# A change to a kernel

A Trainium2 kernel in raw Bass for eight cores. Each change is traced through the code before it is run; then its result is given, and at the end why.

## The inputs

The reference program's inputs, by name, type and shape, before any split over the cores:

~~~text
L0_attn_x: float32 [8, 2048, 1024]
L0_attn_time_decay: float32 [1024]
L0_attn_time_first: float32 [1024]
L0_attn_time_mix_k: float32 [1, 1, 1024]
L0_attn_time_mix_v: float32 [1, 1, 1024]
L0_attn_time_mix_r: float32 [1, 1, 1024]
L0_attn_W_k: float32 [1024, 1024]
L0_attn_W_v: float32 [1024, 1024]
L0_attn_W_r: float32 [1024, 1024]
L0_attn_W_o: float32 [1024, 1024]
L0_ffn_wqkv: float32 [2, 1024, 1536]
L0_ffn_q_scale: float32 [2, 64]
L0_ffn_k_scale: float32 [2, 64]
L0_ffn_wo: float32 [2, 512, 1024]
L0_ffn_ln_g: float32 [2, 1024]
L0_ffn_ln_b: float32 [2, 1024]
L0_ffn_w1: float32 [2, 1024, 5460]
L0_ffn_b1: float32 [2, 5460]
L0_ffn_w2: float32 [2, 2730, 1024]
L0_ffn_b2: float32 [2, 1024]
~~~

## The kernel

This version passes the check below. Parts that the changes do not touch are left out, as marked.

~~~python
import math
import numpy as np
from contextlib import ExitStack
import concourse.bass as bass
import concourse.mybir as mybir
from concourse.bass_utils import run_bass_kernel_spmd
F32 = mybir.dt.float32
BF16 = mybir.dt.bfloat16
AF = mybir.ActivationFunctionType
ALU = mybir.AluOpType
AX = mybir.AxisListType
T = 2048
# ... lines 13 to 19 left out
NJ = 22
NSLOT = 44
WIN = 512
FT = 512
NF = T // FT
NT = T // 128
NPS = 4 * NF
# ... lines 27 to 74 left out
        self.sem = sem
# ... lines 76 to 83 left out
    def at(self, *name):
        return self.table.get(name, 1) if self.dry else self.table[name]
# ... lines 86 to 92 left out
def build(nc):
# ... lines 94 to 105 left out
    wrT_h = dt("wrT", [D, D], "ExternalInput")
    woT_h = dt("woT", [D, D], "ExternalInput")
    wqkv_h = dt("wqkv", [2, D, 1536], "ExternalInput")
    wof_h = dt("wof", [2, INNER, D], "ExternalInput")
    w1i_h = dt("w1i", [2, D, NSLOT * 128], "ExternalInput")
    w2p_h = dt("w2p", [2, NJ * 128, D], "ExternalInput")
    x1_h = nc.dram_tensor("x1", [T, D], BF16).ap()
    ya_h = dt("ya", [T + 1, D])
    yb_h = dt("yb", [T + 1, D])
    b2r_h = dt("b2r", [2, D], "ExternalInput")
    es = ExitStack()
    with es:
        sem = lambda nm: es.enter_context(nc.semaphore(nm))
        pe_done, dve_done, act_done, pool_done = (
            Done(sem("pe_done")), Done(sem("dve_done")),
            Done(sem("act_done")), Done(sem("pool_done")))
        ENGINES = (pe_done, dve_done, act_done, pool_done)
        smw_in, cbf_in, zero_out = sem("smw_in"), sem("cbf_in"), sem("zero_out")
        wk_in, wv_in, wr_in = ([sem(f"{nm}{h}_in") for h in range(2)]
                               for nm in ("wk", "wv", "wr"))
        wo_in = sem("wo_in")
        xa_in = [sem(f"xa{k}_in") for k in range(2)]
        xb_in = [sem(f"xb{k}_in") for k in range(2)]
# ... lines 129 to 134 stand in the diff
        rot_in = [[sem(f"rot{l}{k}_in") for k in range(2)] for l in range(2)]
        qks_in = [sem(f"qks{l}_in") for l in range(2)]
        w1_in = [[sem(f"w1_{l}g{g}_in") for g in range(6)] for l in range(2)]
        w2_in = [sem(f"w2_{l}_in") for l in range(2)]
        b2_in = [sem(f"b2_{l}_in") for l in range(2)]
        yl_in = [[sem(f"yl{l}{k}_in") for k in range(2)] for l in range(2)]
        ys_in = [[sem(f"ys{l}{k}_in") for k in range(3)] for l in range(2)]
        yf_out = [[sem(f"yf{l}{k}_out") for k in range(3)] for l in range(2)]
        x1_in = [sem(f"x1_{k}_in") for k in range(2)]
        sb = lambda nm, shp, dty: es.enter_context(nc.sbuf_tensor(nm, shp, dty))
        ncres = sum(cbf_off[nm][1] for nm in cbf_res)
        CBF = sb("CBF", [128, ncres], BF16)
        SMW = sb("SMW", [128, SMALL_COLS], F32)
        def cbf(nm, r0=0, r1=128):
            o, w = cbf_off[nm]
            return CBF[r0:r1, o:o + w]
        def smw(nm):
            o, w = SMALL_OFF[nm]
            return SMW[:, o:o + w]
        front = ExitStack()
        fsb = lambda nm, shp, dty: front.enter_context(
            nc.sbuf_tensor(nm, shp, dty))
        WK = fsb("WK", [128, CH, D], BF16)
# ... lines 158 to 199 left out
        class Attn:
# ... lines 201 to 220 left out
                self.T2 = asb("T2", [128, 2, 1024], F32)
                self.SQ = asb("SQ", [128, 1024], F32)
                self.QKB = asb("QKB", [128, 2, 1024], BF16)
                self.YT = asb("YT", [128, 4, D], BF16)
                self.HQ = asb("HQ", [128, 2, CH, 128], BF16)
                self.RT = asb("RT", [128, 2, 4, 256], F32)
                self.QKS = asb("QKS", [128, 256], F32)
                asb("YRGAP", [128, YRGAP], F32)
                self.YR = asb("YR", [128, 3, D], F32)
                self.PS = pa.enter_context(
                    nc.psum_tensor(f"psa_l{l}", [128, 4096], F32))
                pa.close()
            def bank(self, b):
                return self.PS[:, 512 * b:512 * b + 512]
            def slot(self, hp):
                return 1536 if hp == 3 else 0
            def score(self, hp):
                return self.PS[:, self.slot(hp):self.slot(hp) + 1280]
            def spare(self, hp):
                o = self.slot(hp) + 1280
                return self.PS[:, o:o + 256].bitcast(BF16)
            def qkv(self, n, i):
                return self.bank(i if n == 0 else 3 + i)
# ... lines 244 to 250 stand in the diff
                return self.bank(6).bitcast(BF16)
            def o(self):
                return self.bank(7)
        class Ffn:
            def __init__(self, l):
                pb = ExitStack()
                bsb = lambda nm, shp, dty: pb.enter_context(
                    nc.sbuf_tensor(nm + f"_l{l}", shp, dty))
                self.W1G = [None] * 6
                for g in (4, 5, 0, 1, 2, 3):
                    self.W1G[g] = bsb(f"W1G{g}", [128, CH, 1024 if g < 5 else 512], BF16)
                self.W2P = bsb("W2P", [128, NJ, 1024], BF16)
                self.HACT = bsb("HACT", [128, NJ, FT], BF16)
                self.HB = bsb("HB", [128, CH, FT], BF16)
                self.ZN = bsb("ZN", [128, 4, D], BF16)
                self.YL = bsb("YL", [128, 2, D], F32)
                self.YS = bsb("YS", [128, 3, D], F32)
                self.B2 = bsb("B2B", [128, D], F32)
                self.GE = bsb("GE", [128, 2, FT], BF16)
                self.X1 = bsb("X1T", [128, 2, D], BF16)
                self.BS = bsb("BS", [128, 4, 12], F32)
                self.MV = bsb("MV", [128, 4, 4], F32)
                ps = lambda nm, w, dty: pb.enter_context(
# ... lines 274 to 370 left out
                if 0 <= ps - 5 < NT:
                    out_pe(pe, ps - 5)
        def window(n):
            ch = []
            for kk in range(5):
                c = n - 4 + kk
                if c < 0:
                    continue
                mask = "maskA" if kk == 0 else "maskB" if kk == 4 else None
                ch.append((c % RING, mask))
            return ch
        def hq_pe(pe, l, n):
            R = A[l]
            pe.wait_ge(yt_in[l][n % 4], 32 * (n // 4 + 1))
            for c in range(CH):
                i = pe.transpose(R.hqt(n)[:, c * 128:c * 128 + 128],
                                 R.YT[:, n % 4, c * 128:c * 128 + 128], cbf("ident"))
            i.then_inc(pe_done.sem, pe_done.tick("ht", l, n))
        def hq_half(pe, l, n, half):
            R = A[l]
            pe.wait_ge(yt_in[l][n % 4], 32 * (n // 4 + 1))
            qk_tr(pe, R.spare(1 + half), R.YT[:, n % 4, 512 * half:512 * half + 512])
        def qkv_pe(pe, l, n, w):
# ... lines 394 to 399 stand in the diff
                elif n > 2:
                    pe.wait_ge(act_done.sem, act_done.at("ex", l, n - 3, 3, 1))
            for kc in range(CH):
                i = pe.matmul(R.qkv(n, w), R.HQ[:, n % 2, kc, :],
                              R.WQKV[:, kc, 512 * w:512 * w + 512],
                              start=(kc == 0), stop=(kc == CH - 1))
            i.then_inc(pe_done.sem, pe_done.tick("g" + "qkv"[w], l, n))
        def qk_tr(pe, dst, src):
            for c in range(4):
                i = pe.transpose(dst[:, c * 128:c * 128 + 128],
                                 src[:, c * 128:c * 128 + 128], cbf("ident"))
            return i
        def score_pe(pe, l, n, hp):
            R = A[l]
            S = R.score(hp)
            ch = window(n)
            if hp == 0:
                pe.wait_ge(act_done.sem, act_done.at("kr", l, n))
                pe.wait_ge(act_done.sem, act_done.at("qz", l, n))
                if n:
                    pe.wait_ge(act_done.sem, act_done.at("ex", l, n - 1, 2, 1))
                    if n + 2 < NT:
                        pe.wait_ge(dve_done.sem, dve_done.at("hq", l, n + 2, 1))
# ... lines 423 to 482 left out
                    pe.wait_ge(dve_done.sem, dve_done.at("on", l, n - 1))
# ... lines 484 to 490 left out
                hh = 2 * hp + h
                for kk in range(len(ch)):
                    i = pe.matmul(R.o()[:, hh * 64:hh * 64 + 64],
                                  R.PTB[:, hp % 2, h, kk * 128:kk * 128 + 128],
                                  R.VR[:, ch[kk][0], hh * 64:hh * 64 + 64],
                                  start=(kk == 0), stop=(kk == len(ch) - 1))
            i.then_inc(pe_done.sem, pe_done.tick("pv", l, n, hp))
        def ot_pe(pe, l, n):
            R = A[l]
            pe.wait_ge(dve_done.sem, dve_done.at("on", l, n))
            pe.wait_ge(dve_done.sem, dve_done.at("pt", l, n + 1, 0, 1) if n + 1 < NT
                       else dve_done.at("pt", l, n, 3, 1))
            qk_tr(pe, R.ptr()[:, 0:512], R.OTK[:, n % 2, :]
                  ).then_inc(pe_done.sem, pe_done.tick("ot", l, n))
        def qkt_pe(pe, l, n):
            R = A[l]
            if n + 1 < NT:
                pe.wait_ge(act_done.sem, act_done.at("vr", l, n + 1))
            else:
                pe.wait_ge(act_done.sem, act_done.at("ex", l, n - 2, 3, 1))
            pe.wait_ge(pool_done.sem, pool_done.at("qn", l, n))
            qk_tr(pe, R.qkt()[:, 0:512], R.QKB[:, n % 2, 0:512])
            qk_tr(pe, R.qkt()[:, 512:1024], R.QKB[:, n % 2, 512:1024]
                  ).then_inc(pe_done.sem, pe_done.tick("qkt", l, n))
# ... lines 515 to 520 stand in the diff
                    pe.wait_ge(act_done.sem, act_done.at("sq", l, n + 3, 0))
                else:
                    pe.wait_ge(act_done.sem, act_done.at("ex", l, n if n + 1 == NT else n, 3, 1))
            for kc in range(4):
                i = pe.matmul(R.wo(half), R.OF[:, n % 2, kc, :],
                              R.WOF[:, kc, half * 512:half * 512 + 512],
                              start=(kc == 0), stop=(kc == 3))
            i.then_inc(pe_done.sem, pe_done.tick("wo", l, n, half))
        def attn_pe(pe, l):
            R = A[l]
            for n in range(3):
                if l == 0:
                    if n == 0:
# ... lines 534 to 544 stand in the diff
            qk_tr(pe, R.ptr()[:, 0:512], R.QKB[:, 0, 0:512])
            qk_tr(pe, R.ptr()[:, 512:1024], R.QKB[:, 0, 512:1024]
                  ).then_inc(pe_done.sem, pe_done.tick("qkt", l, 0))
            score_pe(pe, l, 0, 0)
            for n in range(NT):
                ahead = n + 2 < NT
                if ahead:
                    qkv_pe(pe, l, n + 2, 0)
                if n:
                    pv_pe(pe, l, n - 1, 3)
                ptr_pe(pe, l, n, 0, 0)
                ptr_pe(pe, l, n, 0, 1)
                score_pe(pe, l, n, 1)
                if ahead:
                    qkv_pe(pe, l, n + 2, 1)
                if n:
                    ot_pe(pe, l, n - 1)
                if ahead:
                    qkv_pe(pe, l, n + 2, 2)
                pv_pe(pe, l, n, 0)
                ptr_pe(pe, l, n, 1, 0)
                if n:
                    wo_pe(pe, l, n - 1, 0)
                if n + 1 < NT:
# ... lines 569 to 589 left out
        def tp(l, fb, p, half):
            if fb:
                return F[l].TP[half][:]
            return A[l].bank((0, 1, 2, 5)[2 * p + half]).bitcast(BF16)
# ... lines 594 to 611 left out
        def ffn_pe(pe, l):
            R = F[l]
            for fb in range(NF):
                pe.wait_ge(dve_done.sem, dve_done.at("hb", l, fb, 1, 1))
                for j in range(NJ):
                    jp = j % 2
                    if fb == 0 and j == 1:
                        pe.wait_ge(dve_done.sem, dve_done.at("ya", l, NT - 1, 1))
                    if fb == 0 and j % 4 == 0:
                        pe.wait_ge(w1_in[l][j // 4], 16)
                    if fb or j >= 2:
                        pe.wait_ge(dve_done.sem,
                                   dve_done.at("hact", l, fb, j - 2) if j >= 2
                                   else dve_done.at("hact", l, fb - 1, NJ - 2 + j))
                    for bank, s_ in ((R.BG[jp], 2 * j + 1), (R.BA[jp], 2 * j)):
                        for kc in range(CH):
                            i = pe.matmul(bank[:],
                                          R.W1G[j // 4][:, kc, s_ % 8 * 128:
                                                        s_ % 8 * 128 + 128],
                                          R.HB[:, kc, :], start=(kc == 0),
                                          stop=(kc == CH - 1))
                        i.then_inc(pe_done.sem,
                                   pe_done.tick("w1g" if s_ % 2 else "w1a", l, fb, j))
# ... lines 635 to 640 stand in the diff
                            pe.wait_ge(dve_done.sem, dve_done.at("hact", l, fb, NJ - 3))
                            if fb:
                                pe.wait_ge(dve_done.sem, dve_done.at("ys", l, fb - 1, 3, 0))
                        elif fb or tc:
                            pe.wait_ge(dve_done.sem,
                                       dve_done.at("ys", l, fb, tc - 1, half) if tc
                                       else dve_done.at("ys", l, fb - 1, 3, 1))
                        for j in range(NJ):
                            if first and j >= NJ - 2:
                                pe.wait_ge(dve_done.sem, dve_done.at("hact", l, fb, j))
                            i = pe.matmul(R.BY[half][:],
                                          R.HACT[:, j, tc * 128:tc * 128 + 128],
                                          R.W2P[:, j, half * 512:half * 512 + 512],
                                          start=(j == 0), stop=(j == NJ - 1))
                        i.then_inc(pe_done.sem, pe_done.tick("w2", l, fb, tc, half))
                    if tc < 2 and fb + 1 < NF:
                        zt_pe(pe, l, fb + 1, tc)
        def stats_v(v, BS, MV, srcs, *name):
            for h in range(2):
                if dve_done.n:
                    v.wait_ge(dve_done.sem, dve_done.n)
                v.bn_stats(BS[:, 6 * h:6 * h + 6], srcs[h]
                           ).then_inc(dve_done.sem, dve_done.tick())
# ... lines 664 to 827 left out
                    if 0 <= g < NT:
                        z_v(v, g)
                    mix_v(v, 1, ps // 4 + 1)
                    mix_v(v, 2, ps // 4 + 1)
        def hq_v(v, l, n):
            R = A[l]
            v.wait_ge(pe_done.sem, pe_done.at("ht", l, n))
            if n >= 2:
                v.wait_ge(pe_done.sem, pe_done.at("gv", l, n - 2))
            v.tensor_copy(R.HQ[:, n % 2, :, :],
                          R.hqt(n).rearrange("p (c n) -> p c n", c=8)
                          ).then_inc(dve_done.sem, dve_done.tick("hq", l, n, 1))
        def hqh_v(v, l, n, half):
            R = A[l]
            v.wait_ge(pe_done.sem, pe_done.at("s", l, n - 3, 1 + half))
            v.tensor_copy(R.HQ[:, n % 2, 4 * half:4 * half + 4, :],
                          R.spare(1 + half).rearrange("p (c n) -> p c n", c=4)
                          ).then_inc(dve_done.sem, dve_done.tick("hq", l, n, half))
        def rope_v(v, l, n, w):
            R = A[l]
            p = n % 2
            qk = R.qkv(n, w).rearrange("p (h d) -> p h d", h=8)
            t1 = R.T1[:, p, 512 * w:512 * w + 512].rearrange("p (h d) -> p h d", h=8)
            t2 = R.T2[:, p, 512 * w:512 * w + 512].rearrange("p (h d) -> p h d", h=8)
# ... lines 852 to 857 stand in the diff
            v.wait_ge(act_done.sem, act_done.at("sq", l, n, w))
            v.tensor_tensor(t1, qk, rt[:, 0, w].unsqueeze(1).to_broadcast([128, 8, 64]),
                            ALU.mult).then_inc(dve_done.sem, dve_done.tick())
            v.tensor_tensor(t2[:, :, 0:32], qk[:, :, 32:64],
                            rt[:, 1, w, 0:32].unsqueeze(1).to_broadcast([128, 8, 32]),
                            ALU.mult).then_inc(dve_done.sem, dve_done.tick())
            v.tensor_tensor(t2[:, :, 32:64], qk[:, :, 0:32],
                            rt[:, 1, w, 32:64].unsqueeze(1).to_broadcast([128, 8, 32]),
                            ALU.mult).then_inc(dve_done.sem, dve_done.tick("t2", l, n, w))
        def ss_v(v, l, n):
            R = A[l]
            v.wait_ge(act_done.sem, act_done.at("sq", l, n, 1))
            if n >= 2:
                v.wait_ge(act_done.sem, act_done.at("rn", l, n - 2))
            v.reduce_sum(R.SS[:, n % 2, :], R.SQ[:].rearrange("p (h d) -> p h d", h=16),
                         axis=AX.X).then_inc(dve_done.sem, dve_done.tick("sr", l, n))
            v.wait_ge(dve_done.sem, dve_done.at("sr", l, n))
            v.tensor_scalar_max(R.SS[:, n % 2, :], R.SS[:, n % 2, :], 1e-24
                                ).then_inc(dve_done.sem, dve_done.tick("ss", l, n))
        def max_v(v, l, n, hp):
            R = A[l]
            u = 4 * n + hp
            nk = 128 * len(window(n))
            v.wait_ge(pe_done.sem, pe_done.at("s", l, n, hp))
# ... lines 882 to 895 left out
            v.tensor_copy(R.PTB[:, u % 2, 1, 0:nk], R.ptr()[:, 0:nk]
                          ).then_inc(dve_done.sem, dve_done.tick("pt", l, n, hp, 1))
        def on_v(v, l, n):
            R = A[l]
            v.wait_ge(act_done.sem, act_done.at("ex", l, n, 3, 1))
            if n >= 2:
                v.wait_ge(dve_done.sem, dve_done.at("on", l, n - 2))
            v.reciprocal(R.RC[:, n % 2, :], R.SM[:, n % 2, :]
                         ).then_inc(dve_done.sem, dve_done.tick("rc", l, n))
            v.wait_ge(pe_done.sem, pe_done.at("pv", l, n, 3))
            v.wait_ge(dve_done.sem, dve_done.at("rc", l, n))
            v.tensor_tensor(R.OTK[:, n % 2, :].rearrange("p (h d) -> p h d", h=8),
                            R.o().rearrange("p (h d) -> p h d", h=8),
                            R.RC[:, n % 2, :].unsqueeze(2).to_broadcast([128, 8, 64]),
                            ALU.mult
                            ).then_inc(dve_done.sem, dve_done.tick("on", l, n))
        def ya_v(v, l, n, half):
            R = A[l]
            if half == 0:
                v.wait_ge(yr_in[l][n % 3], 16 * (n // 3 + 1))
            v.wait_ge(pe_done.sem, pe_done.at("wo", l, n, half))
            yr = R.YR[:, n % 3, half * 512:half * 512 + 512]
            v.tensor_tensor(yr, yr, R.wo(half), ALU.add
# ... lines 919 to 925 stand in the diff
                    ss_v(v, l, n)
            max_v(v, l, 0, 0)
            for n in range(NT):
                ahead = n + 2 < NT
                if n:
                    on_v(v, l, n - 1)
                pt_v(v, l, n, 0)
                if ahead:
                    rope_v(v, l, n + 2, 0)
                max_v(v, l, n, 1)
                if n + 3 < NT:
                    hqh_v(v, l, n + 3, 0)
                if ahead:
                    rope_v(v, l, n + 2, 1)
                else:
                    zs_v(v, l, 0, n + 2 - NT)
                if n:
                    ya_v(v, l, n - 1, 0)
                max_v(v, l, n, 2)
                if n + 3 < NT:
                    hqh_v(v, l, n + 3, 1)
                pt_v(v, l, n, 1)
                if n:
# ... lines 949 to 1002 left out
        def ffn_v(v, l):
            R = F[l]
            for fb in range(NF):
                for j in range(NJ):
                    jp = j % 2
                    v.wait_ge(pe_done.sem, pe_done.at("w1a", l, fb, j))
                    v.wait_ge(act_done.sem, act_done.at("gelu", l, fb, j))
                    v.wait_ge(dve_done.sem, dve_done.n)
                    v.scalar_tensor_tensor(R.HACT[:, j, :], R.BA[jp][:],
                                           smw(f"b1i{l}")[:, 2 * j:2 * j + 1],
                                           R.GE[:, jp, :], ALU.add, ALU.mult
                                           ).then_inc(dve_done.sem,
                                                      dve_done.tick("hact", l, fb, j))
                    if fb + 1 < NF and j in (7, 15):
                        zs_v(v, l, fb + 1, j // 8)
                    if fb + 1 < NF and j in (9, 17):
                        zn_v(v, l, fb + 1, j // 8 - 1)
                for tc in range(4):
                    n = 4 * fb + tc
                    for half in range(2):
                        v.wait_ge(pe_done.sem, pe_done.at("w2", l, fb, tc, half))
                        v.wait_ge(pool_done.sem, pool_done.at("yb2", l, n))
                        v.wait_ge(dve_done.sem, dve_done.n)
                        ys = R.YS[:, n % 3, half * 512:half * 512 + 512]
# ... lines 1027 to 1032 stand in the diff
                        hb_v(v, l, fb + 1, tc)
                    if l == 1:
                        v.wait_ge(act_done.sem, act_done.at("fr", n))
                        v.wait_ge(dve_done.sem, dve_done.n)
                        v.tensor_scalar(R.YS[:, n % 3, :], R.YS[:, n % 3, :],
                                        R.MV[:, 2 + n % 2, 0:1],
                                        R.MV[:, 2 + n % 2, 2:3],
                                        ALU.subtract, ALU.mult
                                        ).then_inc(dve_done.sem,
                                                   dve_done.tick("fn", n))
        def rstd1_s(s, MV, ready, *name):
            s.wait_ge(dve_done.sem, ready)
            s.activation(MV[:, 2:3], MV[:, 1:2], AF.Ln, bias=smw("eps")
                         ).then_inc(act_done.sem, act_done.tick())
            s.wait_ge(act_done.sem, act_done.n)
            s.activation(MV[:, 2:3], MV[:, 2:3], AF.Exp, scale=-0.5
                         ).then_inc(act_done.sem, act_done.tick(*name))
        def h_s(s, t):
            rstd1_s(s, MV1[:, t, :], dve_done.at("m1", t), "r1", t)
            s.wait_ge(pool_done.sem, pool_done.at("n1", t))
            if t >= 2:
                s.wait_ge(pe_done.sem, pe_done.at("tr", t - 2))
            s.activation(HT[:, t % 2, :], XA[:, t % 2, :], AF.Identity,
                         bias=MV1[:, t, 3:4], scale=MV1[:, t, 2:3]
# ... lines 1057 to 1151 left out
                last = p == 3 and ps + 1 < NPS
                if ps < NPS:
                    vr_s(s, ps)
                    sg_s(s, ps)
                if 0 <= g < NT:
                    rstd1_s(s, MV2[:, g % 2, :], dve_done.at("m2", g), "r2", g)
                if ps < NPS:
                    e_s(s, ps)
                if last:
                    sc_s(s, 0, ps // 4 + 1)
                if ps + 5 < NT:
                    ht_s(s, ps + 5)
                if ps + 6 < NT:
                    h_s(s, ps + 6)
                if 0 <= g < NT and not last:
                    y0_s(s, g)
                if ps < NPS:
                    rq_s(s, ps)
                if last:
                    if 0 <= g < NT:
                        y0_s(s, g)
                    sc_s(s, 1, ps // 4 + 1)
                    sc_s(s, 2, ps // 4 + 1)
# ... lines 1175 to 1180 stand in the diff
                         ).then_inc(act_done.sem, act_done.tick("sq", l, n, w))
        def vr_s2(s, l, n):
            R = A[l]
            s.wait_ge(pe_done.sem, pe_done.at("gv", l, n))
            s.activation(R.VR[:, n % RING, :], R.qkv(n, 2), AF.Copy
                         ).then_inc(act_done.sem, act_done.tick("vr", l, n))
        def rn_s(s, l, n):
            R = A[l]
            s.wait_ge(dve_done.sem, dve_done.at("ss", l, n))
            if n >= 4:
                s.wait_ge(pool_done.sem, pool_done.at("qn", l, n - 4))
            s.activation(R.RN[:, n % 4, :], R.SS[:, n % 2, :], AF.Ln
                         ).then_inc(act_done.sem, act_done.tick("ln", l, n))
            s.wait_ge(act_done.sem, act_done.at("ln", l, n))
            s.activation(R.RN[:, n % 4, :], R.RN[:, n % 4, :], AF.Exp, scale=-0.5
                         ).then_inc(act_done.sem, act_done.tick("rn", l, n))
        def qk_src(l, n, o):
            src = (A[l].qkt() if n else A[l].ptr())[:, o:o + 512]
            return src.rearrange("p (c n) -> p c n", c=4)
        def qz_s(s, l, n):
            R = A[l]
            s.wait_ge(pe_done.sem, pe_done.at("qkt", l, n))
            for h in range(2):
# ... lines 1204 to 1292 left out
        def ffn_s(s, l):
            R = F[l]
            for fb in range(NF):
                for j in range(NJ):
                    jp = j % 2
                    s.wait_ge(pe_done.sem, pe_done.at("w1g", l, fb, j))
                    if fb or j >= 2:
                        s.wait_ge(dve_done.sem,
                                  dve_done.at("hact", l, fb, j - 2) if j >= 2
                                  else dve_done.at("hact", l, fb - 1, NJ - 2 + j))
                    s.wait_ge(act_done.sem, act_done.n)
                    s.activation(R.GE[:, jp, :], R.BG[jp][:], AF.Gelu,
                                 bias=smw(f"b1i{l}")[:, 2 * j + 1:2 * j + 2]
                                 ).then_inc(act_done.sem,
                                            act_done.tick("gelu", l, fb, j))
                    if fb + 1 < NF and j in (7, 15):
# ... lines 1309 to 1361 left out
        def front_g(g):
# ... lines 1363 to 1380 left out
            for ps in range(NPS + 6):
# ... lines 1382 to 1392 left out
                    g.tensor_copy(H[:, b % 2, :, 1:2], H[:, 1 - b % 2, :, FT + 1:FT + 2]
                                  ).then_inc(pool_done.sem, pool_done.tick("hc", b))
                if ps + 6 < NT:
                    n1_g(g, ps + 6)
                if 0 <= q < NT:
                    n3_g(g, q)
                if ps < NPS:
                    carry2_g(g, ps)
                elif ps == NPS:
                    g.wait_ge(pe_done.sem, pe_done.at("r", NPS - 1, 1))
                    g.wait_ge(dve_done.sem, dve_done.at("mix", 2, NF - 1))
                    wa_g(g, 0)
                elif ps == NPS + 1:
                    g.wait_ge(dve_done.sem, dve_done.at("wk", NPS - 1))
                    g.wait_ge(act_done.sem, act_done.at("rq", NPS - 1))
                    yt_g(g, 0, 0)
                    yt_g(g, 0, 1)
                elif ps <= NPS + 3:
                    yt_g(g, 0, ps - NPS)
        def wait_stores(e, sems, n):
            for k in range(len(sems)):
                uses = (n - k + len(sems) - 1) // len(sems)
                if uses > 0:
# ... lines 1416 to 1422 stand in the diff
            if l == 0:
                wof_g(g, 0)
        def yt_g(g, l, n):
            R = A[l]
            r0 = n * 128
            if l == 0:
                g.wait_ge(y0_out[n % 2], 16 * (n // 2 + 1))
                if n:
# ... lines 1431 to 1436 stand in the diff
            g.dma_start(out=R.YT[:, n % 4, 0:512], in_=ya_h[r0 + 1:r0 + 129, 0:512]
                        ).then_inc(yt_in[l][n % 4], 16)
            g.dma_start(out=R.YT[:, n % 4, 512:1024], in_=ya_h[r0:r0 + 128, 512:1024]
                        ).then_inc(yt_in[l][n % 4], 16)
        def rt_g(g, l, fb):
            R = A[l]
            g.wait_ge(rot_in[l][fb % 2], 16 * (fb // 2 + 1))
            if fb == 0:
                g.wait_ge(qks_in[l], 16)
            rt = R.RT[:, fb % 2, :, :]
            g.tensor_tensor(rt, rt, R.QKS[:].unsqueeze(1).to_broadcast([128, 4, 256]),
                            ALU.mult
                            ).then_inc(pool_done.sem, pool_done.tick("rt", l, fb))
        def qkb_g(g, l, n):
            R = A[l]
            p = n % 2
            for w in range(2):
                ws = slice(512 * w, 512 * w + 512)
                g.wait_ge(dve_done.sem, dve_done.at("t2", l, n, w))
                g.tensor_tensor(R.T1[:, p, ws], R.T1[:, p, ws], R.T2[:, p, ws], ALU.add
                                ).then_inc(pool_done.sem, pool_done.tick("ka", l, n, w))
        def qkn_g(g, l, n):
            R = A[l]
            p = n % 2
            g.wait_ge(act_done.sem, act_done.at("rn", l, n))
            g.wait_ge(pool_done.sem, pool_done.at("ka", l, n, 1))
            if n >= 2:
                g.wait_ge(pe_done.sem, pe_done.at("qkt", l, n - 2))
            g.tensor_tensor(R.QKB[:, p, :].rearrange("p (h d) -> p h d", h=16),
                            R.T1[:, p, :].rearrange("p (h d) -> p h d", h=16),
                            R.RN[:, n % 4, :].unsqueeze(2).to_broadcast([128, 16, 64]),
                            ALU.mult
                            ).then_inc(pool_done.sem, pool_done.tick("qn", l, n))
# ... lines 1470 to 1480 stand in the diff
                g.memset(R.QZ[64 - 64 * h:128 - 64 * h, h, :, :, :], 0.0
                         ).then_inc(pool_done.sem, pool_done.tick("qz", l, h))
                g.wait_ge(pool_done.sem, pool_done.at("qz", l, h))
            rt_g(g, l, 0)
            for n in range(2):
                qkb_g(g, l, n)
                qkn_g(g, l, n)
            for n in range(4, 7):
                yt_g(g, l, n)
            for n in range(NT):
                if n % 4 == 1 and n + 4 < NT:
                    rt_g(g, l, n // 4 + 1)
                if n + 2 < NT:
                    qkb_g(g, l, n + 2)
                if n + 7 < NT:
                    yt_g(g, l, n + 7)
                if n + 2 < NT:
                    qkn_g(g, l, n + 2)
                if n in (2, 5, 8, 11):
                    w1_g(g, l, n // 3)
            g.wait_ge(pe_done.sem, pe_done.at("gv", l, NT - 1))
            w1_g(g, l, 4)
            w1_g(g, l, 5)
        def w1_g(g, l, i):
            je = min(4 * i + 4, NJ)
# ... lines 1506 to 1509 left out
        def yb2_g(g, l, n):
            R = F[l]
            g.wait_ge(ys_in[l][n % 3], 16 * (n // 3 + 1))
            g.tensor_tensor(R.YS[:, n % 3, :], R.YS[:, n % 3, :], R.B2[:], ALU.add
                            ).then_inc(pool_done.sem, pool_done.tick("yb2", l, n))
# ... lines 1515 to 1521 left out
        def ffn_g(g, l):
# ... lines 1523 to 1525 left out
            for jj in range(0, NJ, 4):
                je = min(jj + 4, NJ)
# ... lines 1528 to 1532 left out
            for n in range(4 * NF):
                if l == 0 and n == 4 * NF - 4:
                    g.wait_ge(pe_done.sem, pe_done.at("w1a", 0, NF - 1, NJ - 1))
# ... lines 1536 to 1538 left out
                if n + 2 < 4 * NF:
                    yb2_g(g, l, n + 2)
            if l == 1:
                fo_g(g, 4 * NF - 1)
# ... lines 1543 to 1552 left out
        def front_y(y):
# ... lines 1554 to 1561 left out
            for ps in range(NPS + 6):
# ... lines 1563 to 1574 left out
                if ps == NPS + 1:
                    y.wait_ge(dve_done.sem, dve_done.at("wk", NPS - 1))
                    y.wait_ge(act_done.sem, act_done.at("rq", NPS - 1))
                    tables_y(y, 0)
        def yr_y(y, l, n):
            if l == 0:
                y.wait_ge(y0_out[n % 2], 16 * (n // 2 + 1))
            if n >= 3:
                y.wait_ge(ya_out[l][n % 3], 16 * (n // 3))
            y.dma_start(out=A[l].YR[:, n % 3, :],
                        in_=ya_h[1 + n * 128:1 + n * 128 + 128, :]
                        ).then_inc(yr_in[l][n % 3], 16)
        def rt_y(y, l, fb):
            if fb >= 2:
                y.wait_ge(dve_done.sem, dve_done.at("t2", l, 4 * fb - 5, 1))
            y.dma_start(out=A[l].RT[:, fb % 2, :, :],
                        in_=rot_h[fb * FT:fb * FT + FT, :]
                        .rearrange("(t p) c -> p t c", p=128)
                        ).then_inc(rot_in[l][fb % 2], 16)
        def tables_y(y, l):
            y.dma_start(out=A[l].QKS[:], in_=qks_h[l:l + 1, :].to_broadcast([128, 256])
                        ).then_inc(qks_in[l], 16)
            rt_y(y, l, 0)
            rt_y(y, l, 1)
        def attn_y(y, l):
            R = A[l]
# ... lines 1601 to 1607 stand in the diff
                if n % 4 == 3 and n // 4 + 2 < NF:
                    rt_y(y, l, n // 4 + 2)
                if n == NT - 3:
                    yl_y(y, l, 0, 0, 2)
                elif n == NT - 2:
                    yl_y(y, l, 0, 2, 4)
                y.wait_ge(dve_done.sem, dve_done.at("ya", l, n, 1))
                y.dma_start(out=yb_h[1 + n * 128:1 + n * 128 + 128, :],
                            in_=R.YR[:, n % 3, :]
                            ).then_inc(ya_out[l][n % 3], 16)
                if n + 3 < NT:
                    yr_y(y, l, n + 3)
        def yl_y(y, l, fb, t0=0, t1=4):
            R = F[l]
            for tc in range(t0, t1):
                n = 4 * fb + tc
                r0 = n * 128
                if n == 0:
                    y.wait_ge(zero_out, 32)
                    y.wait_ge(dve_done.sem, dve_done.at("t2", l, NT - 1, 1))
                if fb == 0:
                    y.wait_ge(ya_out[l][n % 3], 16 * (n // 3 + 1))
                if n >= 2:
                    y.wait_ge(dve_done.sem, dve_done.at(
# ... lines 1632 to 1638 left out
        def ys_y(y, l, n):
            R = F[l]
            if n >= 3:
                y.wait_ge(yf_out[l][n % 3], 16 * (n // 3))
            y.dma_start(out=R.YS[:, n % 3, :], in_=yb_h[1 + n * 128:1 + n * 128 + 128, :]
                        ).then_inc(ys_in[l][n % 3], 16)
            if l == 1:
                if n >= 2:
                    y.wait_ge(pool_done.sem, pool_done.at("fo", n - 2))
                y.dma_start(out=R.X1[:, n % 2, :], in_=x1_h[n * 128:n * 128 + 128, :]
                            ).then_inc(x1_in[n % 2], 16)
        def ffn_y(y, l):
            R = F[l]
            y.wait_ge(pe_done.sem, pe_done.at("wo", l, NT - 1, 1))
            wait_stores(y, ya_out[l], 4 * NF)
            y.dma_start(out=R.B2[:], in_=b2r_h[l:l + 1, :].to_broadcast([128, D])
                        ).then_inc(b2_in[l], 16)
            ys_y(y, l, 0)
            ys_y(y, l, 1)
            for fb in range(NF):
                if fb + 1 < NF:
                    yl_y(y, l, fb + 1)
                for tc in range(4):
                    n = 4 * fb + tc
                    if n + 2 < 4 * NF:
                        ys_y(y, l, n + 2)
                    if l == 0:
                        y.wait_ge(dve_done.sem, dve_done.at("ys", l, fb, tc, 1))
# ... lines 1667 to 1672 stand in the diff
                                    in_=R.YS[:, n % 3, :]
                                    ).then_inc(yf_out[l][n % 3], 16)
            if l == 1:
                wait_stores(y, yf_out[1], 4 * NF)
        def tensor_program(pe):
            rwkv_pe(pe)
            for l in range(2):
                attn_pe(pe, l)
                ffn_pe(pe, l)
        def vector_program(v):
            rwkv_v(v)
            for l in range(2):
                attn_v(v, l)
                ffn_v(v, l)
        def scalar_program(s):
            rwkv_s(s)
            for l in range(2):
                attn_s(s, l)
                ffn_s(s, l)
        def gpsimd_program(g):
            front_g(g)
            for l in range(2):
                attn_g(g, l)
# ... lines 1696 to 1727 left out
def _small_params(inp):
# ... lines 1729 to 1739 left out
    for l in range(2):
# ... lines 1741 to 1744 left out
        for j in range(NJ):
# ... lines 1746 to 1751 left out
def _prep_weights(inp):
# ... lines 1753 to 1762 left out
    d["wof"] = np.ascontiguousarray(inp["L0_ffn_wo"], np.float32)
    w1 = inp["L0_ffn_w1"]
    w1i = np.zeros((2, D, NSLOT, 128), np.float32)
    for j in range(NJ):
# ... lines 1767 to 1770 left out
    w2 = inp["L0_ffn_w2"]
    w2p = np.zeros((2, NJ * 128, D), np.float32)
    w2p[:, :HID, :] = w2
# ... lines 1774 to 1794 left out
~~~

## The check

Each version is built for the chip and then run in the instruction-level simulator with its race detector on. The run must end, and the outputs must be finite and agree with the reference within bounds. A version can fail by a data race, a semaphore race, a deadlock, NaN or inf, wrong values, a read of memory that it has not written, or a refusal by the build. The simulator fills memory that was never written with NaN and refuses most reads of bytes that still belong to an earlier tile.

## Change 1, to the kernel above

~~~diff
--- before.py
+++ after.py
@@ -129,6 +129,7 @@
         x1_out = [sem(f"x1_{k}_out") for k in range(2)]
         y0_out = [sem(f"y0_{k}_out") for k in range(2)]
         wa_in = [sem(f"wa{l}_in") for l in range(2)]
+        wof_in = [sem(f"wof{l}_in") for l in range(2)]
         yt_in = [[sem(f"yt{l}{k}_in") for k in range(4)] for l in range(2)]
         yr_in = [[sem(f"yr{l}{k}_in") for k in range(3)] for l in range(2)]
         ya_out = [[sem(f"ya{l}{k}_out") for k in range(3)] for l in range(2)]
@@ -244,7 +245,7 @@
             def wo(self, half):
                 return self.bank(3 + half)
             def hqt(self, n):
-                return self.bank((2, 5, 7)[n]).bitcast(BF16)
+                return self.bank((2, 6, 7)[n]).bitcast(BF16)
             def qkt(self):
                 return self.bank(5).bitcast(BF16)
             def ptr(self):
@@ -394,6 +395,9 @@
             R = A[l]
             if w == 0:
                 pe.wait_ge(dve_done.sem, dve_done.at("hq", l, n, 1))
+                if n == 1 and l:
+                    pe.wait_ge(act_done.sem, act_done.at("gelu", 0, NF - 1, NJ - 1))
+                    pe.wait_ge(dve_done.sem, dve_done.at("ys", 0, NF - 1, 3, 1))
                 if n == 2:
                     pe.wait_ge(dve_done.sem, dve_done.at("t2", l, 1, 1))
                     pe.wait_ge(act_done.sem, act_done.at("sq", l, 1, 0))
@@ -515,6 +519,8 @@
         def wo_pe(pe, l, n, half):
             R = A[l]
             if half == 0:
+                if n == 0:
+                    pe.wait_ge(wof_in[l], 16)
                 pe.wait_ge(act_done.sem, act_done.at("of", l, n))
                 if n + 3 < NT:
                     pe.wait_ge(dve_done.sem, dve_done.at("t2", l, n + 3, 1))
@@ -534,11 +540,12 @@
                         pe.wait_ge(dve_done.sem, dve_done.at("dd", NPS - 1))
                     elif n == 1:
                         pe.wait_ge(act_done.sem, act_done.at("rg", NPS - 1, 1))
+                        pe.wait_ge(dve_done.sem, dve_done.at("z", NT - 2, 1))
                     else:
                         pe.wait_ge(dve_done.sem, dve_done.at("z", NT - 1, 1))
-                hq_pe(pe, l, n)
-            pe.wait_ge(wa_in[l], 32)
-            for n in range(2):
+                    hq_pe(pe, l, n)
+            pe.wait_ge(wa_in[l], 16)
+            for n in range(l, 2):
                 for w in range(3):
                     qkv_pe(pe, l, n, w)
             pe.wait_ge(pool_done.sem, pool_done.at("qn", l, 0))
@@ -635,6 +642,13 @@
                 if fb == 0:
                     pe.wait_ge(w2_in[l], 96)
                 for tc in range(4):
+                    if l == 0 and fb == NF - 1 and tc == 3:
+                        pe.wait_ge(act_done.sem, act_done.at("gelu", 0, fb, NJ - 2))
+                        for n in range(3):
+                            hq_pe(pe, 1, n)
+                        pe.wait_ge(wa_in[1], 16)
+                        for w in range(3):
+                            qkv_pe(pe, 1, 0, w)
                     for half in range(2):
                         first = tc == 0 and half == 0
                         if first:
@@ -852,6 +866,8 @@
             rt = R.RT[:, n // 4 % 2, n % 4, :].rearrange("p (s w d) -> p s w d", s=2, w=2)
             v.wait_ge(pe_done.sem, pe_done.at("g" + "qkv"[w], l, n))
             if w == 0:
+                if l and n == 0:
+                    v.wait_ge(pe_done.sem, pe_done.at("w2", 0, NF - 1, 3, 1))
                 v.wait_ge(pool_done.sem, pool_done.at("rt", l, n // 4))
                 if n >= 2:
                     v.wait_ge(pool_done.sem, pool_done.at("qn", l, n - 2))
@@ -919,7 +935,8 @@
                             ).then_inc(dve_done.sem, dve_done.tick("ya", l, n, half))
         def attn_v(v, l):
             for n in range(3):
-                hq_v(v, l, n)
+                if l == 0 or n == 2:
+                    hq_v(v, l, n)
                 if n < 2:
                     rope_v(v, l, n, 0)
                     rope_v(v, l, n, 1)
@@ -1027,6 +1044,9 @@
                         v.tensor_tensor(ys, ys, R.BY[half][:], ALU.add
                                         ).then_inc(dve_done.sem,
                                                    dve_done.tick("ys", l, fb, tc, half))
+                    if l == 0 and fb == NF - 1 and tc == 2:
+                        hq_v(v, 1, 0)
+                        hq_v(v, 1, 1)
                     if l == 1:
                         lnstat_v(v, R, R.YS[:, n % 3, :], 2 + n % 2, "fv", n)
                     if tc < 2 and fb + 1 < NF:
@@ -1175,6 +1195,8 @@
         def sq_s(s, l, n, w):
             R = A[l]
             s.wait_ge(pe_done.sem, pe_done.at("g" + "qkv"[w], l, n))
+            if l and n == 0 and w == 0:
+                s.wait_ge(pe_done.sem, pe_done.at("w2", 0, NF - 1, 3, 1))
             if n and w == 0:
                 s.wait_ge(dve_done.sem, dve_done.at("sr", l, n - 1))
             s.activation(R.SQ[:, 512 * w:512 * w + 512], R.qkv(n, w), AF.Square
@@ -1416,7 +1438,7 @@
                     e.wait_ge(sems[k], 16 * uses)
         def wof_g(g, l):
             g.dma_start(out=A[l].WOF[:], in_=wof_h[l].rearrange("(kc p) o -> p kc o", p=128)
-                        ).then_inc(wa_in[l], 16)
+                        ).then_inc(wof_in[l], 16)
         def wa_g(g, l):
             g.dma_start(out=A[l].WQKV[:], in_=wqkv_h[l].rearrange("(c p) o -> p c o", p=128)
                         ).then_inc(wa_in[l], 16)
@@ -1431,6 +1453,10 @@
                     g.wait_ge(y0_out[(n - 1) % 2], 16 * ((n - 1) // 2 + 1))
                 else:
                     g.wait_ge(zero_out, 32)
+            else:
+                g.wait_ge(yf_out[0][n % 3], 16 * (n // 3 + 1))
+                if n:
+                    g.wait_ge(yf_out[0][(n - 1) % 3], 16 * ((n - 1) // 3 + 1))
             if n >= 4:
                 g.wait_ge(pe_done.sem, pe_done.at("s", l, n - 7, 2) if n >= 7
                           else pe_done.at("ht", l, n - 4))
@@ -1470,11 +1496,11 @@
         def attn_g(g, l):
             R = A[l]
             if l:
-                g.wait_ge(pe_done.sem, pe_done.at("w2", 0, NF - 1, 3, 1))
-                wait_stores(g, yf_out[0], 4 * NF)
-                wof_g(g, 1)
                 for n in range(4):
                     yt_g(g, l, n)
+                g.wait_ge(pe_done.sem, pe_done.at("w2", 0, NF - 1, 3, 1))
+                wof_g(g, 1)
+                g.wait_ge(pool_done.sem, pool_done.at("yb2", 0, NT - 1))
             else:
                 g.wait_ge(pool_done.sem, pool_done.at("n3", NT - 1))
             for h in range(2):
@@ -1601,7 +1627,6 @@
             if l:
                 y.wait_ge(pe_done.sem, pe_done.at("w2", 0, NF - 1, 3, 1))
                 wait_stores(y, yf_out[0], 4 * NF)
-                tables_y(y, 1)
             for n in range(3):
                 yr_y(y, l, n)
             for n in range(NT):
@@ -1667,6 +1692,9 @@
                         y.dma_start(out=ya_h[1 + n * 128:1 + n * 128 + 128, :],
                                     in_=R.YS[:, n % 3, :]
                                     ).then_inc(yf_out[l][n % 3], 16)
+                        if n == 4 * NF - 4:
+                            y.wait_ge(pe_done.sem, pe_done.at("w1a", 0, NF - 1, NJ - 1))
+                            tables_y(y, 1)
                     else:
                         y.wait_ge(pool_done.sem, pool_done.at("fo", n))
                         y.dma_start(out=out_h[n * 128:n * 128 + 128, :],
~~~

### Trace

1. Hunks, in order.
   - New semaphores `wof_in`.
   - `hqt(1)` moves from bank 5 to bank 6.
   - `qkv_pe` gains two waits for `n == 1 and l`.
   - `wo_pe` waits on `wof_in[l]`.
   - `attn_pe` adds a `z` wait, keeps `hq_pe` for l = 0 only, takes `wa_in` at 16 and starts `qkv_pe` at n = l.
   - `ffn_pe` runs `hq_pe(1, 0..2)` and `qkv_pe(1, 0, w)` before the last tc.
   - `rope_v` and `sq_s` gain a w2 wait.
   - `attn_v` and `ffn_v` move `hq_v(1, 0)` and `hq_v(1, 1)`.
   - `wof_g` increments `wof_in`. `yt_g` waits per tile on `yf_out[0]`.
   - `attn_g` issues `yt_g` before the w2 wait and drops `wait_stores`.
   - `tables_y(1)` moves into `ffn_y`.

2. Semaphore counts. `wa_g` and `wof_g` both added 16 to `wa_in`, total 32. Now `wa_in[l]` reaches 16 from WQKV and `wof_in[l]` reaches 16 from WOF. PE waits 16 for each, before `qkv_pe` and before `wo_pe(0, 0)`. For l = 1 the wait on `wa_in[1]` moves into `ffn_pe` and is repeated in `attn_pe`. Each semaphore has one DMA, so 16 means fully landed. The `wa_g(1)` call is not in the printed part of `attn_g`; it must lie in lines 1536-1538 or nearby, which are left out.

3. Is the token order of `yt_g(1, n)` covered without `wait_stores`? Tile n reads ya rows n*128+1..n*128+128 and n*128..n*128+127. The stores of tile n write rows 1+n*128 on.
   - n = 0: `yf_out[0][0] >= 16`; row 0 was covered by the same queue's earlier `zero_out` wait.
   - n = 3: slot 0 at 32, and slot 2 at 16 for tile 2.
   - n = 15: slot 0 at 96 (tiles 0, 3, 6, 9, 12, 15 make six), and tile 14 in slot 2 at 80.

   Could two stores of one slot be in flight and fill the count together? `ys_y` for n >= 3 waits `yf_out[l][n % 3]` at `16 * (n // 3)` before reloading that slot, and store n follows the add on that load. One store per slot is in flight, so the count is exact.

4. Does the new order deadlock? Last fb, n = 12..15.
   - SP stores 12, then waits `w1a(0, NF-1, 21)`. That matmul precedes w2 of tc 0, so it is already met. Then `tables_y(1)`, and `ys_y(15)`, which needs store 12 (slot 0 at 80).
   - Pool finishes `yb2(15)`, which needs only that load, then `yt_g(1, 0..3)`, whose stores are old.
   - PE at tc 3 waits gelu 20, `yt_in[1][0..2] >= 32` and `wa_in[1] >= 16`. None depends on PE's later work.
   - DVE, after `ys(…, 2, 1)`, runs `hq_v(1, 0)` on `ht(1, 0)`, which PE has issued by then. `qkv_pe(1, 0, 0)` waits `hq(1, 0, 1)`, which DVE produces next.

   PE then does w2 of tc 3 on `ys(…, 2, half)`, placed earlier on DVE. No cycle appears.

5. PSUM under the early work. The FFN bank order is left out. The waits indicate it: at fb 0 the j = 1 wait on `ya` protects an attention `wo` bank (3 or 4), and `tp` for fb 0 uses 0, 1, 2, 5. `hqt(0)` is bank 2, `hqt(1)` 6, `hqt(2)` 7; `qkv(0, w)` takes banks 0, 1, 2 and `qkv(1, w)` takes 3, 4, 5.

   Does bank 0, 1 or 2 still have a reader at tc 3? PE waited `hact(NJ-1)` at tc 0, and each hact waits its gelu, so BA and BG are drained in both parities. TP was read by hb, which PE awaited at the head of the fb through `hb(l, fb, 1, 1)`. Only BY is live. The added wait on `ys(0, NF-1, 3, 1)` stands before `qkv(1, 0)`, which places BY among banks 3-5. Moving `hqt(1)` off bank 5 agrees with that. A BY in 0-2 would collide, but no printed line shows one.

6. Bank reuse inside attention. `qkv(0, 2)` overwrites bank 2, which held `hqt(0)`; PE waited `hq(l, 0, 1)` at w == 0. `ptr()` is bank 6, now also `hqt(1)`. The first `qk_tr` into `ptr()` comes after `qkv_pe(l, 1, 0)`, which waits `hq(l, 1, 1)`, so the copy out is done. Bank 7 is `o()`. Its first pv comes after `qkv_pe(l, 2, 0)`, whose `hq(l, 2, 1)` wait closes it.

7. Layer 0, bank 6. `hq_pe(0, 1)` now follows `z(NT-2, 1)`, while `hq_pe(0, 2)` into bank 7 follows `z(NT-1, 1)`. Is bank 6 still read by `z(NT-1, 0)`? That would be so if the front used one bank per half; if banks alternate by tile, tile 14 in 6 and tile 15 in 7, the wait is exact. `out_pe` and `z_v` are left out, so this stays unproved. The printed pair of waits fits tile parity.

8. SBUF of the early writes. YT, HQ, RT and QKS of layer 1 are written while w2 runs. FFN sizes per partition: W1G 88 KiB, W2P 44, HACT 22, then HB 8, ZN 8, YL 8 and YS 12. W2P, HACT and YS are live at tc 3; HB, ZN and YL are dead after `w1a(0, NF-1, 21)`. YT, HQ, RT and QKS take 8 + 4 + 8 + 1 = 21 KiB against those 24 KiB. `yl_y` waits on the last `t2` before loading YL, which agrees with RT lying under YL. YRGAP and lines 201-220 are left out, so the exact offset cannot be formed.

   Ordering for the dead region: Pool waits that w1a inside `ffn_g` at n = 12, ahead of `yt_g`; SP waits it before `tables_y`; DVE's HQ copy follows `ht`, which follows w1a on PE.

9. Other early users. T1 and T2 are first written by `rope_v(1, 0, 0)`, which now waits `w2(0, NF-1, 3, 1)`. SQ is written by `sq_s` with the same wait, and later ACT writes stand behind it. Pool's QZ and WOF writes still follow its own w2 wait. The dropped `wait_stores` protected YS as a store source; YR keeps that wait on SP, and QZ and WOF come after w2 and the yb2 wait.

10. HQ slots. `hq_v(1, 2)` stays in `attn_v` after the ropes of n = 0 and 1, and waits `gv(1, 0)` before slot 0. `qkv_pe(1, 1, w)` uses slot 1, filled in `ffn_v`. Here every `ht`, `hq`, `gv` and `w2` name has one tick, and PE's order ht, g, w2 matches the waits.

11. Weighing. No printed line yields a certain fault; deadlock, counts and bank reuse close. The riskiest new access is the early `yt_g`/`hq_v` traffic under the running w2, closed for HB, ZN and YL by the wait on `w1a(0, NF-1, NJ-1)`. What remains is the hidden layout, and the `z(NT-2, 1)` wait for bank 6, either of which would show as a data race. The forecast is a pass.

Verdict before the run: it passes the check (chance of passing: 72 in 100).

### Result

The version passed the check. It also gave the right result on a Trainium2 chip.

## Why change 1 passed

A near version failed with a data race:

~~~text
RaceCondition: Serialization hazard (Pool instruction with Q7 core 4 writing SBUF partitions 64-79 then Pool instruction with Q7 core 0 writing SBUF partitions 64-79): the earlier instruction is Pool instruction #297 and engine Pool is only synchronized with Pool instructions through #296 when the current instruction issues; two Q7 cores both reading, or both writing, the same 16 SBUF partitions at the same time can corrupt data and hang the Pool engine (seen on trn2 hardware). Make the Pool engine wait for the earlier instruction's completion before it issues the current one.
Earlier instruction:
[cut]
~~~

From that version to this one:

~~~diff
--- before.py
+++ after.py
@@ -1501,4 +1501,5 @@
                 g.wait_ge(pe_done.sem, pe_done.at("w2", 0, NF - 1, 3, 1))
                 wof_g(g, 1)
+                g.wait_ge(pool_done.sem, pool_done.at("yb2", 0, NT - 1))
             else:
                 g.wait_ge(pool_done.sem, pool_done.at("n3", NT - 1))
~~~

The place where this could most easily have broken is the Pool handover from the FFN to layer 1. `yb2_g` writes `R.YS[:, n % 3, :]` from partition 0, so core 4 holds partitions 64-79. The first `g.memset(R.QZ[64 - 64 * h:128 - 64 * h, ...` (h = 0) starts at partition 64, so its core 0 holds 64-79. Settled rule: cores are counted from the operand's start partition. The GPSIMD skill page adds that consecutive Pool instructions are no barrier between cores, so program order does not suffice.

The removed `wait_stores(g, yf_out[0], 4 * NF)` had covered this: each store follows the `ys` add, which waits `yb2`. The remaining wait on `w2(0, NF - 1, 3, 1)` reaches only tile 14, because PE waited `ys` of tc 2, which waited `yb2(0, 14)`; the last `yb2` is unordered. The near version's message fits: core 4 against core 0 on 64-79, synchronized through #296 but not #297. The `w2` wait already covers `yb2(0, 14)`, and the one added wait, on `yb2(0, NT - 1)`, clears the report, so #297 is that last `yb2`; the first memset is the printed Pool write after it that starts at partition 64. The one line that differs, `g.wait_ge(pool_done.sem, pool_done.at("yb2", 0, NT - 1))`, waits for that completion. Layer 0 has its own wait on `n3(NT - 1)`.

The trace in hindsight. Step 9 came closest: it saw `wait_stores` go and the yb2 wait stand before QZ, but gave YS as a store source as the reason and never raised the Q7 core hazard. Step 11 therefore named another access as riskiest.

Step 9 is false in "QZ and WOF come after w2 and the yb2 wait": `wof_g(g, 1)` is issued before the yb2 wait, after w2 only. Step 4's "which PE has issued by then" is unsupported: PE reaches `ht(1, 0)` only after `w2(0, NF - 1, 2, 1)` and may still be waiting on `yt_in[1][0]` when DVE arrives; the wait on `ht` inside `hq_v` is what orders the copy.

Step 2 (where `wa_g(1)` stands), step 5 (BY in banks 3-5), step 7 (`z(NT-1, 0)` and bank 6) and step 8 (SBUF offsets) rested on left-out lines or inference; the simulator pass settles that no race arises there in this run.

To carry over. When a Pool wait on stores is removed, check whether it also ordered the last Pool compute write before the next Pool instruction whose operand starts at another partition, since the cores then map differently.
